# A change to a kernel

A Trainium2 kernel in raw Bass. Each change is traced through the code before it is run; then its result is given, and at the end why.

## The inputs

From the reference program:

~~~python
kernel_name = 'mk_gps_d1_gnn_r8_08c565'
~~~

The reference program's inputs, by name, type and shape:

~~~text
x: float32 [6250, 256]
src: int32 [100000]
dst: int32 [100000]
edge_attr_64: float32 [100000, 64]
node_vec1: float32 [6250, 1]
L0_gnn_W_self: float32 [256, 256]
L0_gnn_W_func: float32 [256, 256]
L0_gnn_W_att: float32 [1, 576]
L0_mix_Wq: float32 [256, 256]
L0_mix_bq: float32 [256]
L0_mix_Wk: float32 [256, 256]
L0_mix_bk: float32 [256]
L0_mix_Wv: float32 [256, 256]
L0_mix_bv: float32 [256]
L0_mix_Wo: float32 [256, 256]
L0_mix_bo: float32 [256]
L0_mix_W1: float32 [256, 1024]
L0_mix_b1: float32 [1024]
L0_mix_W2: float32 [1024, 256]
L0_mix_b2: float32 [256]
L0_mix_ln1_g: float32 [256]
L0_mix_ln1_b: float32 [256]
L0_mix_ln2_g: float32 [256]
L0_mix_ln2_b: float32 [256]
L0_ffn_router_w1: float32 [256, 128]
L0_ffn_router_b1: float32 [128]
L0_ffn_router_w2: float32 [128, 6]
L0_ffn_router_b2: float32 [6]
L0_ffn_expert_w1: float32 [6, 256, 256]
L0_ffn_expert_b1: float32 [6, 256]
L0_ffn_expert_w2: float32 [6, 256, 256]
L0_ffn_expert_b2: float32 [6, 256]
L0_ffn_expert_w3: float32 [6, 256, 256]
L0_ffn_expert_b3: float32 [6, 256]
~~~

## The kernel

This version passes the check below. Parts that the changes do not touch are left out, as marked.

~~~python
from contextlib import ExitStack
import concourse.bass as bass
from concourse import mybir
F32 = mybir.dt.float32
I32 = mybir.dt.int32
U32 = mybir.dt.uint32
BF16 = mybir.dt.bfloat16
F32R = mybir.dt.float32r
ALU = mybir.AluOpType
ACT = mybir.ActivationFunctionType
AX = mybir.AxisListType
N, D = 6250, 256
E, ED = 100000, 64
R = 125
GROUP = 2 * R
GROUPS = N // GROUP
BLOCKS = N // R
PAIRS = E // (2 * R)
STEPS = 450
QS, CS = 75, 6
JS = 2 * CS
LROW = CS * 2 * R
FF = 1024
FC = FF // 128
HEAD = 32
EXPERTS = 6
LO = 128
HIS = -(-N // LO)
# ... lines 29 to 32 left out
BIG = 1e30
BIG = 1e30
EPS = 1e-5
ROUND = 12582912.0
class Own:
    def __init__(self, eng, sem, per, group):
        self.eng, self.sem, self.per, self.group, self.k = eng, sem, per, group, 0
    def did(self, ins):
        ins.then_inc(self.sem, 1)
        self.k += 1
    def settle(self):
        self.eng.wait_ge(self.sem, self.group * self.per + self.k)
    def end(self):
        assert self.k == self.per, (self.k, self.per)
def freed(eng, sem, count):
    if not (isinstance(count, int) and count <= 0):
        eng.wait_ge(sem, count)
def repeated(eng, n, body):
    body(0)
    with eng.Fori(1, n) as i:
        body(i)
def build(nc, x, src, dst, attr, wselfT, wfuncT, wfunc, att_nodes, att_edge, wq, wk, wv, wo, w1, w2,
# ... lines 55 to 57 left out
    with ctx:
        def sb(name, shape, dt=F32, stack=ctx):
            return stack.enter_context(nc.sbuf_tensor(name, shape, dt))
        sems = {}
        def s(name):
            if name not in sems:
                sems[name] = ctx.enter_context(nc.semaphore(name))
# ... lines 65 to 70 stand in the diff
        ew_d = nc.dram_tensor("ew_d", (PAIRS, 2 * R), F32).ap()
        blk_d = nc.dram_tensor("blk_d", (STEPS,), I32).ap()
        lr_d = nc.dram_tensor("lr_d", (QS, 2 * LROW), BF16).ap()
        def rows_of(t, g):
            v = t.rearrange("(g j p) d -> g p j d", j=2, p=R)
            return v[bass.ds(g, 1)].rearrange("g p j d -> (g p) j d")
        ident = sb("ident", [128, 128])
# ... lines 78 to 81 left out
        iota_t = sb("iota_t", [1, PAIRS])
        iota_p = sb("iota_p", [128, 1])
        iota_h = sb("iota_h", [R, HIS])
        ones_row = sb("ones_row", [1, 128])
        rv = sb("rv", [R, 6, D])
        rb2_bc = sb("rb2_bc", [R, EXPERTS])
        awe = sb("awe", [R, ED])
        bq_c = sb("bq_c", [128, 2])
        b1_c = sb("b1_c", [128, FC])
        rb1_c = sb("rb1_c", [128, 1])
        eb_c = sb("eb_c", [128, 2, EXPERTS, 2])
        eb3_s = sb("eb3_s", [EXPERTS, D])
        wself_s = sb("wself_s", [128, 2, D])
        wfunc_s = sb("wfunc_s", [128, 2, D])
        wfuncT_s = sb("wfuncT_s", [128, 2, D])
        rw1_s = sb("rw1_s", [128, 2, 128])
        rw2_s = sb("rw2_s", [128, EXPERTS])
        attn_c = sb("attn_c", [128, 2, 2])
        u_s = sb("u_s", [128, 2, 2])
        a_s = sb("a_s", [R, 2, JS])
        s1_rows = sb("s1_rows", [HIS, LO])
        blk_row = sb("blk_row", [1, STEPS], I32)
        acc = sb("acc", [R, BLOCKS * (D + 1)])
# ... lines 105 to 112 left out
        ew_l, reset, e_l, b_l = early(0), early(1, LROW + 1), early(2), early(4)
        valid, t_l, f_l = early(5), early(6), early(7)
        attr_s = acc[:, 5 * (LROW + 4):5 * (LROW + 4) + 2 * CHUNK * ED].rearrange("p (h k f) -> p h k f", h=2, f=ED)
        ew_n = acc[:, 6 * (LROW + 4) + CHUNK * ED:6 * (LROW + 4) + CHUNK * ED + E // R]
        tabs = sb("tabs", [QS, 8, CS])
        tab_i = sb("tab_i", [QS, 2, CS], I32)
# ... lines 119 to 121 left out
        sm = sb("sm", [QS, 8])
        smr = sb("smr", [1, 12, 92])
        work = sb("work", [128, 16 * 512])
        def w(k, shape, n=1):
            v = work[0:shape[0], 512 * k:512 * (k + n)]
            size = 1
            for a in shape[1:]:
                size *= a
            v = v[:, 0:size]
            if len(shape) == 3:
# ... lines 132 to 143 stand in the diff
        m_q, m_e, m_r, m_n = w(2, [128, 2, GROUP]), w(3, [128, 2, GROUP]), w(4, [128, 2, GROUP]), w(5, [128, 2, GROUP])
# ... lines 145 to 147 left out
        f_x, f_mix, f_an, f_aT = w(2, [R, 2, D]), w(3, [R, 2, D]), w(4, [R, 2, D]), w(5, [128, 2, GROUP])
        f_t, f_x1, f_xT, f_x2 = w(6, [R, 2, D]), w(7, [R, 2, D]), w(8, [128, 2, GROUP]), w(9, [R, 2, D])
# ... lines 150 to 152 left out
        st = sb("st", [R, 2, 6])
        mv = sb("mv", [R, 2, 2])
        lnv = sb("lnv", [R, 2])
        rstd = sb("rstd", [R, 2])
        st2, mv2 = sb("st2", [R, 2, 6]), sb("mv2", [R, 2, 2])
        lnv2, rstd2 = sb("lnv2", [R, 2]), sb("rstd2", [R, 2])
        dn = sb("dn", [R, 3, 2])
# ... lines 160 to 168 left out
        wexpv = wexp[:].rearrange("p (l e c n) -> p l e c n", l=3, e=EXPERTS, c=2)
# ... lines 170 to 174 left out
        wq_s = sb("wq_s", [128, 2, D], stack=place)
        wo_s = sb("wo_s", [128, 2, D], stack=place)
        w1_s = sb("w1_s", [128, 2, FF], stack=place)
        w2_s = sb("w2_s", [128, FC, D], stack=place)
# ... lines 179 to 183 left out
        a_u = sb("a_u", [R, QS, JS], stack=place)
# ... lines 185 to 187 left out
        ring = sb("ring", [R, 2 * CS, D + 1], stack=place)
# ... lines 189 to 195 left out
        bank = [ctx.enter_context(nc.psum_tensor(f"bank{i}", [128, 512], F32)) for i in range(8)]
        def pt(b):
            return bank[b][:, 0:2 * GROUP].rearrange("p (c n) -> p c n", c=2)
        def pr_(b):
            return bank[b][0:R, :].rearrange("p (j n) -> p j n", j=2)
# ... lines 201 to 207 stand in the diff
                sp.dma_start(dst_, src_).then_inc(s(sem), 16)
            with nc.allow_non_contiguous_dma(reason="one index of each pair of edge tiles"):
# ... lines 210 to 240 stand in the diff
            attr_v = attr.rearrange("(p c k) f -> c p k f", p=R, k=CHUNK)
            def pass1(g, more):
                sp.wait_ge(s("p1_xn"), g + 1)
# ... lines 244 to 249 left out
                sp.wait_ge(s("p1_xnT"), g + 1)
# ... lines 251 to 261 left out
            for h in range(2):
                sp.wait_ge(s(f"attr_used{h}"), GROUPS)
            load("ew_out", ew_d.rearrange("t e -> (t e)").rearrange("(p k) -> p k", p=R), ew_n)
            sp.wait_ge(s("p1_s_out"), 32 * GROUPS)
            sp.wait_ge(s("consts"), CONSTS)
            load("s1_in", s1_rows[0:HIS - 1, :], s1_d[0:(HIS - 1) * LO, :].rearrange("(h l) a -> h (l a)", l=LO))
            load("s1_in", s1_rows[HIS - 1:HIS, 0:N - (HIS - 1) * LO], s1_d[(HIS - 1) * LO:N, :].rearrange("n a -> a n"))
# ... lines 269 to 285 stand in the diff
                     xnT_d[bass.ds(g, 1)].rearrange("g p n -> (g p) n"))
                freed(sp, s("m_xb"), g)
                load("m_xn", xn_in, rows_of(xn_rows, g))
            def mix_out(g):
# ... lines 290 to 295 stand in the diff
                    mix_out(i - 1)
            repeated(sp, GROUPS - 1, body)
# ... lines 298 to 308 stand in the diff
            def last_out(g):
                sp.wait_ge(s("f_x2"), EXPERTS * (g + 1))
# ... lines 311 to 317 left out
            sp.wait_ge(s("f_stored"), 16 * GROUPS)
        @block.gpsimd
        def _(pool):
# ... lines 321 to 338 left out
            pool.iota(iota_e[:], [[1, EXPERTS]], base=0, channel_multiplier=0, **iota).then_inc(s("consts"), 1)
            pool.memset(zeros, 0.0).then_inc(s("consts"), 1)
            pool.iota(iota_p[:], [[0, 1]], base=0, channel_multiplier=1, **iota).then_inc(s("consts"), 1)
# ... lines 342 to 348 stand in the diff
                    pool.indirect_dma_start(d_[:, c * 2 * R:(c + 1) * 2 * R], None,
                                            s_.rearrange("(t e) -> t e", e=2 * R), at).then_inc(s("sd_in"), 16)
            pool.wait_ge(s("w_in"), 16 * LOADS_EARLY)
            def body(i):
                own = Own(pool, s("attr_own"), 1, i)
                for h in range(2):
                    pool.wait_ge(s(f"attr_in{h}"), i * 16 + 16)
                    ins = pool.tensor_tensor(attr_s[:, h], attr_s[:, h],
                                             awe[:, None, :].to_broadcast([R, CHUNK, ED]), ALU.mult)
                    if h == 1:
                        ins.then_inc(s("attr_mul1"), 1)
# ... lines 360 to 372 left out
            def body(q):
                for h in range(HS):
                    p = q * HS + h
                    freed(pool, s("selected"), p - HS + 1)
                    pool.tensor_tensor(
# ... lines 378 to 380 left out
                        ALU.subtract).then_inc(s("away"), 1)
# ... lines 382 to 384 left out
            for c in range(CS):
# ... lines 386 to 391 stand in the diff
                    for c in range(CS):
# ... lines 393 to 405 left out
            pool.wait_ge(s("p1_xn_out"), 16 * GROUPS)
            repeated(pool, QS // HS, body)
# ... lines 408 to 419 stand in the diff
        def _(pe):
            def mm(o, l, r, first, last_, **kw):
                return pe.matmul(o, l, r, start=first, stop=last_, **kw)
            pe.wait_ge(s("w_in"), 16 * LOADS_EARLY)
            for c in range(2):
# ... lines 425 to 436 stand in the diff
                pe.wait_ge(s("p1_xn"), g + 1)
# ... lines 438 to 442 left out
                last.then_inc(s("p1_T"), 1)
# ... lines 444 to 475 left out
            pe.wait_ge(s("p1_kv_read"), 2 * GROUPS)
            for a, what in enumerate((src_f, rel_l, hi_l)):
                pe.wait_ge(s("l_done"), a + 1)
                for j in range(JS):
                    last = pe.transpose(bank[1 + 2 * a + j // CS][0:R, (j % CS) * QS:(j % CS + 1) * QS],
                                        what[:, j * R:(j + 1) * R], ident[0:QS, 0:QS])
                    if j % CS == CS - 1:
# ... lines 483 to 499 stand in the diff
                    for j in range(JS):
# ... lines 501 to 503 left out
                    for j in range(JS):
                        last = mm(bank[2 + 2 * h][:, CS * HIS + PART * j:CS * HIS + PART * (j + 1)],
                                  lr_oh[h][0:R, LROW + j * R:LROW + j * R + 128],
                                  s2_p[:, bass.ds(q + j // 2 * QS, 1), :].rearrange("p a k -> p (a k)"), True, True)
# ... lines 508 to 529 stand in the diff
                freed(pe, s("m_min"), 2 * g)
# ... lines 531 to 582 left out
            def body(i, more=True):
# ... lines 584 to 598 left out
                for z in range(2 * CS, 3 * CS):
# ... lines 600 to 609 stand in the diff
                pe.wait_ge(s("f_an"), 2 * (g + 1))
                freed(pe, s("f_aT"), g)
                for c in range(2):
                    for j in range(2):
                        last = pe.transpose(pt(0)[:, c, j * R:(j + 1) * R], f_an[:, j, c * 128:(c + 1) * 128],
# ... lines 615 to 628 stand in the diff
                freed(pe, s("f_xT"), g)
# ... lines 630 to 681 left out
            def layer3(g, e):
                pe.wait_ge(s("f_lo2"), g * 6 + e + 1)
                if e % 2 == 0:
                    freed(pe, s("f_x2"), g * 6 + (e - 1) if e else g * 6)
                else:
                    freed(pe, s("f_x2"), g * 6 + (e - 1))
                h_hi, h_lo = h2_hl[e % 2]
                for j in range(2):
                    f = slice(j * R, (j + 1) * R)
                    for c in range(2):
                        last = exact(pr_(6 + e % 2)[:, j, :], h_lo[:, c, f], h_hi[:, c, f],
                                     w_lo[:, 2, e, c, :], w_hi[:, 2, e, c, :], c == 0, c == 1)
                last.then_inc(s("f_o"), 1)
            def experts(g, between):
# ... lines 696 to 710 left out
                between(gnn)
                layer2(g, 3)
# ... lines 713 to 720 stand in the diff
            pe.wait_ge(s("summed"), STEPS)
# ... lines 722 to 730 left out
        def _(act):
            def ln_rstd(g, var_ready, ln_done, rstd_done, v, l, r):
                act.wait_ge(s(var_ready), g + 1)
                act.activation(l[:], v[:, :, 1], ACT.Ln).then_inc(s(ln_done), 1)
# ... lines 735 to 741 stand in the diff
                act.wait_ge(s("p1_T"), g + 1)
                freed(act, s("p1_kv"), 2 * g)
                freed(act, s("p1_xnT_out"), g * 16)
                act.activation(p_xnT, pt(0), ACT.Copy).then_inc(s("p1_xnT"), 1)
            def p1_c(g):
                act.wait_ge(s("p1_s_ps"), g + 1)
                freed(act, s("p1_s_out"), g * 32)
                act.activation(p_s, bank[1][0:2, 0:GROUP], ACT.Copy).then_inc(s("p1_s"), 1)
            def p1_d(g):
                for j in range(2):
                    act.wait_ge(s("p1_min"), 2 * g + j + 1)
                    act.activation(p_exp[:, j], p_min[:, j], ACT.Exp).then_inc(s("p1_exp"), 1)
# ... lines 754 to 756 left out
            def body(i):
# ... lines 758 to 760 left out
# ... lines 761 to 768 stand in the diff
                act.activation(m_e, m_q, ACT.Exp).then_inc(s("m_exp"), 1)
                freed(act, s("m_phi"), g)
                for o in range(2):
                    act.activation(m_r[:, o], pt(0)[:, o], ACT.Relu, bias=bq_c[:, o:o + 1]).then_inc(s("m_qread"), 1)
            def m_norm(g):
                ln_rstd(GROUPS + g, "var", "ln", "rstd", mv, lnv, rstd)
            def m_turn(g):
                act.wait_ge(s("m_T"), g + 1)
                freed(act, s("m_h"), g * 8)
                act.activation(m_yT, pt(2), ACT.Copy).then_inc(s("m_yT"), 1)
            def m_hidden(g, o2):
                for h in range(2):
# ... lines 781 to 783 left out
                    act.activation(m_h[:, f], bank[5 + h][:, 0:GROUP], ACT.Relu,
                                   bias=b1_c[:, f:f + 1]).then_inc(s("m_hread"), 1)
            def m_norm2(g):
                ln_rstd(g, "m_var2", "m_ln2", "m_rstd2", mv2, lnv2, rstd2)
            def body(i, more=True):
# ... lines 789 to 796 left out
# ... lines 797 to 803 stand in the diff
            body(GROUPS - 1, False)
            m_norm2(GROUPS - 1)
            def f_first(g):
                act.wait_ge(s("f_T"), g + 1)
                freed(act, s("f_gnn"), g)
                act.activation(f_aT, pt(0), ACT.Copy).then_inc(s("f_aT"), 1)
# ... lines 810 to 875 left out
            for l in range(3):
                act.activation(w_hi[:, l], wexpv[:, l], ACT.Copy).then_inc(s("w_hi"), 1)
# ... lines 878 to 882 left out
            repeated(act, GROUPS - 1, body)
            f_experts(GROUPS - 1, lambda f: None)
# ... lines 885 to 898 stand in the diff
                t.settle()
            t.did(v.tensor_scalar(tabs[:, 1, :], tabs[:, 0, :], float(PAIRS - 1), None, ALU.min))
            t.settle()
            t.did(v.tensor_tensor(tabs[:, 2, :], iota_s[:], tabs[:, 1, :], ALU.subtract))
            t.did(v.tensor_copy(tab_i[:, 0, :], tabs[:, 1, :]))
            t.settle()
# ... lines 905 to 954 stand in the diff
                    v.tensor_reduce(ew_n[:, bass.ds((g * 2 + h) * CHUNK, CHUNK)], attr_s[:, h, :, 0:ED // (2 - h)], AX.X,
# ... lines 956 to 964 left out
            v.wait_ge(s("consts"), CONSTS)
# ... lines 966 to 973 left out
            for c in range(CS):
                e_ = slice(c * 2 * R, (c + 1) * 2 * R)
                ins = v.tensor_scalar(rel_l[:, e_], dst_f[:, e_], tabs[:, 4, c:c + 1], None, ALU.subtract)
# ... lines 977 to 994 left out
            def parts(whole, part, sem):
                for k in range(PART):
                    v.tensor_copy(part(k), whole(0)).then_inc(s(sem), 1)
                    if k < PART - 1:
                        v.wait_ge(s(sem), k + 1)
                        t.did(v.tensor_copy(whole(1), part(k)))
# ... lines 1001 to 1011 stand in the diff
            def select(i, h):
                own = Own(v, s("sel_own"), 4 * HS, i)
                own.k = 4 * h
                n = i * HS + h
                v.wait_ge(s("lr_used"), n + 1)
# ... lines 1017 to 1058 left out
            def affine(own, z, mv_, rstd_, gain, bias, o, last_sem):
                for j in range(2):
                    own.did(v.tensor_scalar(z[:, j], z[:, j], mv_[:, j, 0:1], rstd_[:, j:j + 1], ALU.subtract, ALU.mult))
                own.settle()
# ... lines 1063 to 1078 stand in the diff
                own.did(v.tensor_scalar(m_q, pt(1), 1e-6, None, ALU.add))
                own.settle()
                own.did(v.reciprocal(m_q, m_q))
                own.settle()
                freed(v, s("m_o_ps"), g)
                v.tensor_tensor(m_e, pt(2), m_q, ALU.mult).then_inc(s("m_att"), 1)
                own.end()
            def m_project(g):
                own = Own(v, s("mb_own"), 7, g)
                v.wait_ge(s("m_xn"), 16 * (g + 1))
                freed(v, s("m_T"), g)
                v.tensor_tensor(m_z, xn_in, rv[:, 0:1, :].to_broadcast([R, 2, D]), ALU.add).then_inc(s("m_xb"), 1)
                v.wait_ge(s("m_xb"), g + 1)
                v.wait_ge(s("m_o_ps"), g + 1)
                v.tensor_tensor(m_z, pr_(1), m_z, ALU.add).then_inc(s("m_z"), 1)
                v.wait_ge(s("m_z"), g + 1)
                statistics(own, m_z, st, mv).then_inc(s("var"), 1)
                v.wait_ge(s("rstd"), GROUPS + g + 1)
                affine(own, m_z, mv, rstd, 1, 2, m_y, "m_y")
                own.end()
# ... lines 1099 to 1119 left out
            x_.settle()
# ... lines 1121 to 1129 stand in the diff
            x_.did(v.tensor_tensor(e_l, e_l, valid, ALU.mult))
            x_.did(v.tensor_scalar(t_l, valid, BIG, -BIG, ALU.mult, ALU.add))
# ... lines 1132 to 1143 stand in the diff
            v.tensor_copy(sm[:, 3:4], dst_f[:, 0:1]).then_inc(s("summary"), 1)
            v.tensor_copy(sm[:, 4:5], dst_f[:, LROW - 1:LROW]).then_inc(s("summary"), 1)
            v.wait_ge(s("soft_ps"), 2)
# ... lines 1147 to 1160 left out
            x_.settle()
# ... lines 1162 to 1179 stand in the diff
                q = i * HS + z // CS
                for k in range(2):
                    at = lambda a: a[:, bass.ds(q, 1), 2 * (z % CS) + k:2 * (z % CS) + k + 1].rearrange("p a b -> p (a b)")
                    v.tensor_scalar(onehot[:, 2 * (z % CS) + k, :], iota_r[:], at(a_rel), at(a_p), ALU.is_equal,
                                    ALU.mult).then_inc(s("onehot"), 1)
# ... lines 1185 to 1197 left out
            def body(i, more=True):
# ... lines 1199 to 1206 left out
                steps(i, 1)
# ... lines 1208 to 1221 stand in the diff
            v.wait_ge(s("summed"), STEPS)
            v.memset(lg[:], -BIG).then_inc(s("pads"), 1)
            v.memset(pr[:], -1.0).then_inc(s("pads"), 1)
            v.wait_ge(s("pads"), 2)
            def f_mean(g):
# ... lines 1227 to 1237 left out
                for j in range(2):
                    a = acc[:].rearrange("p (g j n) -> p g j n", j=2, n=D + 1)[:, bass.ds(g, 1), j, 0:D]
                    v.tensor_scalar(f_an[:, j], a.rearrange("p g n -> p (g n)"), dn[:, 0, j:j + 1], None,
                                    ALU.mult).then_inc(s("f_an"), 1)
# ... lines 1242 to 1248 stand in the diff
                                       ALU.add).then_inc(s("f_r"), 1)
# ... lines 1250 to 1252 left out
                v.scalar_tensor_tensor(f_x1, f_t, 0.0, f_x, ALU.max, ALU.add).then_inc(s("f_x1"), 1)
                v.wait_ge(s("f_x1"), g + 1)
                statistics(own, f_x1, st, mv).then_inc(s("var"), 1)
                own.end()
            def f_rows2(g):
                v.wait_ge(s("rstd"), 2 * GROUPS + g + 1)
# ... lines 1259 to 1322 left out
            def f_add(g, e):
                v.wait_ge(s("f_o"), g * 6 + e + 1)
                if e:
                    v.wait_ge(s("f_x2"), g * 6 + e)
                for j in range(2):
                    ins = v.scalar_tensor_tensor(f_x2[:, j], pr_(6 + e % 2)[:, j], wt[:, j, e:e + 1], f_x2[:, j],
                                                 ALU.mult, ALU.add)
                ins.then_inc(s("f_x2"), 1)
            def f_experts(g, between):
# ... lines 1332 to 1348 left out
                f_low1(g, 5)
# ... lines 1350 to 1357 stand in the diff
            f_mean(0)
            for l in range(3):
                v.wait_ge(s("w_hi"), l + 1)
                v.tensor_tensor(w_lo[:, l], wexpv[:, l], w_hi[:, l].bitcast(F32), ALU.subtract).then_inc(s("w_lo"), 1)
# ... lines 1362 to 1370 left out
def lay_out(i):
# ... lines 1372 to 1375 left out
    return dict(
        x=a["x"], src=a["src"], dst=a["dst"], attr=a["edge_attr_64"],
        wselfT=c(a["L0_gnn_W_self"].T), wfuncT=c(a["L0_gnn_W_func"].T), wfunc=a["L0_gnn_W_func"],
        att_nodes=c(a["L0_gnn_W_att"][0, :2 * D].reshape(2, 2, 128).transpose(2, 1, 0)),
        att_edge=c(a["L0_gnn_W_att"][:, 2 * D:]),
        wq=a["L0_mix_Wq"], wk=a["L0_mix_Wk"], wv=a["L0_mix_Wv"], wo=a["L0_mix_Wo"], w1=a["L0_mix_W1"], w2=a["L0_mix_W2"],
        bq=col(a["L0_mix_bq"]), b1=col(a["L0_mix_b1"]),
        bkv=c(np.concatenate([a["L0_mix_bk"], a["L0_mix_bv"]])[None]),
        rowvecs=c(np.stack([a["L0_mix_" + k] for k in ("bo", "ln1_g", "ln1_b", "b2", "ln2_g", "ln2_b")])),
        rw1=a["L0_ffn_router_w1"], rb1=col(a["L0_ffn_router_b1"]), rw2=a["L0_ffn_router_w2"], rb2=a["L0_ffn_router_b2"][None],
        ew1=a["L0_ffn_expert_w1"], ew2=a["L0_ffn_expert_w2"], ew3=a["L0_ffn_expert_w3"],
        eb1=c(a["L0_ffn_expert_b1"].reshape(EXPERTS, 2, 128).transpose(2, 0, 1)),
        eb2=c(a["L0_ffn_expert_b2"].reshape(EXPERTS, 2, 128).transpose(2, 0, 1)), eb3=a["L0_ffn_expert_b3"],
# ... lines 1389 to 1400 left out
~~~

## The check

Each version is built for the chip and then run in the instruction-level simulator with its race detector on. The run must end, and the outputs must be finite and agree with the reference within bounds. A version can fail by a data race, a semaphore race, a deadlock, NaN or inf, wrong values, a read of memory that it has not written, or a refusal by the build. The simulator fills memory that was never written with NaN and refuses most reads of bytes that still belong to an earlier tile.

## Change 1, to the kernel above

~~~diff
--- before.py
+++ after.py
@@ -65,6 +65,7 @@
             return sems[name]
         xn_rows = nc.dram_tensor("xn_rows", (N, D), F32).ap()
         xnT_d = nc.dram_tensor("xnT_d", (GROUPS, 128, 2 * GROUP), F32).ap()
+        self_rows = nc.dram_tensor("self_rows", (N, D), F32).ap()
         mix_rows = nc.dram_tensor("mix_rows", (N, D), F32).ap()
         s1_d = nc.dram_tensor("s1_d", (N, 1), F32).ap()
         s2_d = nc.dram_tensor("s2_d", (1, N), F32).ap()
@@ -132,12 +133,14 @@
                 v = v.rearrange("p (a b) -> p a b", a=shape[1])
             return v
         xn_in, xnT_in = w(0, [R, 2, D]), w(1, [128, 2, GROUP])
+        f_self = w(0, [R, 2, D])
         p_x, p_xn, p_xnT = w(2, [R, 2, D]), w(3, [R, 2, D]), w(4, [128, 2, GROUP])
         p_s = w(5, [2, GROUP])
         p_k, p_min, p_exp, p_phi = w(6, [R, 2, D]), w(7, [R, 2, D]), w(8, [R, 2, D]), w(9, [R, 2, D])
         p_v = [w(10, [R, 2, 129]), w(11, [R, 2, 129])]
         wkv_s, bkv_bc, zeros = w(12, [128, 2, 2 * D], 2), w(14, [R, 2 * D]), w(15, [128, 260])
         tab_t = w(10, [1, 2, PAIRS], 2)
+        l_self = w(2, [R, 2, D])
         away, sel = w(6, [R, HS, JS * HIS], 4), w(10, [R, JS, HIS], 2)
         s2_t = w(12, [R, 2, CS * QS], 2)
         s1_t = w(14, [128, 2, HIS])
@@ -201,7 +204,7 @@
         def apart(eng, name):
             eng.sem_inc(s(name), 1)
         block = ctx.enter_context(nc.Block())
-        LOADS_EARLY, LOADS_LATE, CONSTS = 27, 3 * EXPERTS, 8
+        LOADS_EARLY, LOADS_MIX, LOADS_LATE, CONSTS = 6, 21, 3 * EXPERTS, 8
         @block.sync
         def _(sp):
             def load(sem, dst_, src_):
@@ -210,31 +213,31 @@
                 load("dlast_in", dlast[:], dst.rearrange("(t e) -> t e", e=2 * R)[:, 2 * R - 1:2 * R]
                      .rearrange("t e -> e t"))
             cols = lambda t: t.rearrange("(c p) n -> p c n", p=128)
+            load("p1_x", p_x, rows_of(x, 0))
             load("w_in", wfunc_s[:], cols(wfunc))
             load("w_in", attn_c[:], att_nodes)
-            load("p1_x", p_x, rows_of(x, 0))
             load("w_in", wkv_s[:, :, 0:D], cols(wk))
             load("w_in", wkv_s[:, :, D:2 * D], cols(wv))
             load("w_in", bkv_bc, bkv.to_broadcast([R, 2 * D]))
-            load("w_in", wq_s[:], cols(wq))
-            load("w_in", wo_s[:], cols(wo))
-            load("w_in", w1_s[:], cols(w1))
-            load("w_in", w2_s[:], cols(w2))
-            load("w_in", bq_c[:], bq)
-            load("w_in", b1_c[:], b1)
             load("w_in", awe[:], att_edge.to_broadcast([R, ED]))
-            load("w_in", rb2_bc[:], rb2.to_broadcast([R, EXPERTS]))
-            load("w_in", rb1_c[:], rb1)
+            load("w2_in", wq_s[:], cols(wq))
+            load("w2_in", wo_s[:], cols(wo))
+            load("w2_in", w1_s[:], cols(w1))
+            load("w2_in", w2_s[:], cols(w2))
+            load("w2_in", bq_c[:], bq)
+            load("w2_in", b1_c[:], b1)
+            load("w2_in", rb2_bc[:], rb2.to_broadcast([R, EXPERTS]))
+            load("w2_in", rb1_c[:], rb1)
             for k in range(6):
-                load("w_in", rv[:, k, :], rowvecs[k:k + 1, :].to_broadcast([R, D]))
-            load("w_in", eb_c[:, 0], eb1)
-            load("w_in", eb_c[:, 1], eb2)
-            load("w_in", eb3_s[:], eb3)
-            load("w_in", wself_s[:], cols(wselfT))
-            load("w_in", wfuncT_s[:], cols(wfuncT))
-            load("w_in", rw1_s[:], cols(rw1))
-            load("w_in", rw2_s[:], rw2)
-            sp.wait_ge(s("tab_done"), 1)
+                load("w2_in", rv[:, k, :], rowvecs[k:k + 1, :].to_broadcast([R, D]))
+            load("w2_in", eb_c[:, 0], eb1)
+            load("w2_in", eb_c[:, 1], eb2)
+            load("w2_in", eb3_s[:], eb3)
+            load("w2_in", wself_s[:], cols(wselfT))
+            load("w2_in", wfuncT_s[:], cols(wfuncT))
+            load("w2_in", rw1_s[:], cols(rw1))
+            load("w2_in", rw2_s[:], rw2)
+            sp.wait_ge(s("tab_v"), 2)
             load("blk_out", blk_d.rearrange("(q c) -> q c", c=CS), tab_i[:, 1, :])
             sp.wait_ge(s("blk_out"), 16)
             load("blk_in", blk_row[:], blk_d[None, :])
@@ -269,17 +272,23 @@
             sp.wait_ge(s("lr_done"), 2)
             load("lr_out", lr_d, lr_l.rearrange("p a e -> p (a e)"))
             sp.wait_ge(s("lr_out"), 16)
+            def self_out(i):
+                sp.wait_ge(s("l_self"), i + 1)
+                load("self_out", rows_of(self_rows, i), l_self)
+            sp.wait_ge(s("p1_xn_out"), 16 * GROUPS)
+            sp.wait_ge(s("p1_xnT_out"), 16 * GROUPS)
             def body(i):
                 for h in range(HS):
                     freed(sp, s("lr_oh"), i * HS + h - HS + 1)
                     load(f"lr_in{h}", lr_bc[h], lr_d[bass.ds(i * HS + h, 1)].to_broadcast([128, 2 * LROW]))
+                freed(sp, s("l_self_ps"), i)
+                load("self_in", xnT_in.rearrange("p c n -> p (c n)"),
+                     xnT_d[bass.ds(i, 1)].rearrange("g p n -> (g p) n"))
+                if not isinstance(i, int):
+                    self_out(i - 1)
             repeated(sp, QS // HS, body)
-            sp.wait_ge(s("lr_used"), QS)
-            for l, t in enumerate((ew1, ew2, ew3)):
-                for e in range(EXPERTS):
-                    load("wexp_in", wexpv[:, l, e], cols(t[e]))
-            sp.wait_ge(s("p1_xn_out"), 16 * GROUPS)
-            sp.wait_ge(s("p1_xnT_out"), 16 * GROUPS)
+            self_out(GROUPS - 1)
+            sp.wait_ge(s("l_self_ps"), GROUPS)
             def mix_in(g):
                 freed(sp, s("m_q"), g)
                 load("m_xnT", xnT_in.rearrange("p c n -> p (c n)"),
@@ -290,6 +299,10 @@
                 sp.wait_ge(s("m_out"), g + 1)
                 load("m_stored", rows_of(mix_rows, g), m_o)
             mix_in(0)
+            sp.wait_ge(s("lr_used"), QS)
+            for l, t in enumerate((ew1, ew2, ew3)):
+                for e in range(EXPERTS):
+                    load("wexp_in", wexpv[:, l, e], cols(t[e]))
             def body(i):
                 mix_in(i + 1)
                 if not isinstance(i, int):
@@ -298,11 +311,10 @@
             mix_out(GROUPS - 2)
             mix_out(GROUPS - 1)
             sp.wait_ge(s("m_stored"), 16 * (GROUPS + 1))
+            sp.wait_ge(s("self_out"), 16 * GROUPS)
             def last_in(g):
-                freed(sp, s("f_gnn"), g)
-                load("f_xnT", xnT_in.rearrange("p c n -> p (c n)"),
-                     xnT_d[bass.ds(g, 1)].rearrange("g p n -> (g p) n"))
                 freed(sp, s("f_x1"), g)
+                load("f_rows", f_self, rows_of(self_rows, g))
                 load("f_rows", xn_in, rows_of(xn_rows, g))
                 load("f_rows", f_x, rows_of(x, g))
                 load("f_rows", f_mix, rows_of(mix_rows, g))
@@ -342,7 +354,7 @@
             pool.iota(iota_h[:], [[1, HIS]], base=0, channel_multiplier=0, **iota).then_inc(s("consts"), 1)
             pool.memset(s1_rows[:], 0.0).then_inc(s("consts"), 1)
             pool.memset(ring[:, :, D:D + 1], 1.0).then_inc(s("consts"), 1)
-            pool.wait_ge(s("tab_done"), 1)
+            pool.wait_ge(s("tab_v"), 2)
             for c in range(CS):
                 at = bass.IndirectOffsetOnAxis(ap=tab_i[:, 0, c:c + 1], axis=0)
                 for d_, s_ in ((src_i, src), (dst_i, dst)):
@@ -386,6 +398,10 @@
                 pool.indirect_dma_start(ew_l[:, c * 2 * R:(c + 1) * 2 * R], None, ew_d,
                                         bass.IndirectOffsetOnAxis(ap=tab_i[:, 0, c:c + 1], axis=0)
                                         ).then_inc(s("ew_in"), 16)
+            pool.wait_ge(s("soft_v"), 3)
+            for k0, k1 in ((0, 2), (3, 5)):
+                pool.memset(acc[:, k0 * (LROW + 4):k1 * (LROW + 4)], 0.0).then_inc(s("soft_in"), 1)
+            pool.memset(acc[:, 7 * (LROW + 4):], 0.0).then_inc(s("soft_in"), 1)
             def body(i):
                 for h in range(HS):
                     q = i * HS + h
@@ -408,12 +424,16 @@
             def body(g):
                 pool.wait_ge(s("f_an"), 2 * (g + 1))
                 freed(pool, s("f_T1"), g)
-                pool.wait_ge(s("f_rows"), 48 * (g + 1))
+                pool.wait_ge(s("f_rows"), 64 * (g + 1))
                 apart(pool, "past")
                 for j in range(2):
                     pool.tensor_scalar(f_t[:, j], xn_in[:, j], dn[:, 2, j:j + 1], None, ALU.mult).then_inc(s("f_pre"), 1)
+                    pool.tensor_scalar(f_self[:, j], f_self[:, j], dn[:, 1, j:j + 1], None,
+                                       ALU.mult).then_inc(s("f_pre"), 1)
                 pool.tensor_tensor(f_x, f_x, xn_in, ALU.add).then_inc(s("f_pre"), 1)
-                pool.wait_ge(s("f_pre"), 4 * g + 3)
+                pool.wait_ge(s("f_pre"), 7 * g + 4)
+                pool.tensor_tensor(f_t, f_t, f_self, ALU.add).then_inc(s("f_pre"), 1)
+                pool.wait_ge(s("f_pre"), 7 * g + 5)
                 pool.tensor_tensor(f_x, f_x, f_mix, ALU.add).then_inc(s("f_pre"), 1)
             repeated(pool, GROUPS, body)
         @block.tensor
@@ -425,12 +445,12 @@
                 for o in range(2):
                     last = mm(bank[0][:, 2 * c:2 * c + 2], wfunc_s[:, o, c * 128:(c + 1) * 128],
                               attn_c[:, o, :], o == 0, o == 1)
-            last.then_inc(s("u_ps"), 1)
-            pe.wait_ge(s("e_row"), 1)
-            mm(bank[1][0:QS, 0:PAIRS], ones_row[:, 0:QS], tab_t[:, 1, :], True, True).then_inc(s("e_bc"), 1)
-            pe.wait_ge(s("tab_done"), 1)
+            last.then_inc(s("tab_ps"), 1)
+            pe.wait_ge(s("tab_v"), 1)
+            mm(bank[1][0:QS, 0:PAIRS], ones_row[:, 0:QS], tab_t[:, 1, :], True, True).then_inc(s("tab_ps"), 1)
+            pe.wait_ge(s("tab_v"), 2)
             pe.wait_ge(s("ident_done"), 1)
-            pe.wait_ge(s("u_done"), 1)
+            pe.wait_ge(s("tab_v"), 3)
             pe.wait_ge(s("consts"), CONSTS)
             mm(bank[7][:, 0:258], zeros[:, 0:128], zeros[:, 0:258], True, False, skip_group_check=True)
             def transposes(g):
@@ -483,17 +503,27 @@
                         last.then_inc(s("a_ps"), 1)
             pe.wait_ge(s("s1_in"), 32)
             pe.wait_ge(s("kvbd"), 4)
-            pe.transpose(bank[7][:, 0:HIS], s1_rows[:], ident[0:HIS, 0:HIS]).then_inc(s("s1_ps"), 1)
+            pe.transpose(bank[7][:, 0:HIS], s1_rows[:], ident[0:HIS, 0:HIS]).then_inc(s("look_ps"), 1)
             pe.wait_ge(s("s2_in"), 16 * CS)
             pe.wait_ge(s("p1_xnT"), GROUPS)
             for c in range(CS):
                 last = pe.transpose(bank[0][0:R, c * QS:(c + 1) * QS], s2_rows[:, c * R:(c + 1) * R], ident[0:QS, 0:QS])
-            last.then_inc(s("s2_ps"), 1)
+            last.then_inc(s("look_ps"), 1)
             pe.wait_ge(s("a_done"), 6)
             pe.wait_ge(s("s1_parts"), PART)
             pe.wait_ge(s("s2_parts"), PART)
+            pe.wait_ge(s("w2_in"), 16 * LOADS_MIX)
+            def self_part(g):
+                pe.wait_ge(s("self_in"), 16 * (g + 1))
+                freed(pe, s("l_self"), g)
+                for j in range(2):
+                    for c in range(2):
+                        last = mm(pr_(0)[:, j, :], xnT_in[:, c, j * R:(j + 1) * R], wself_s[:, c, :], c == 0, c == 1)
+                last.then_inc(s("l_self_ps"), 1)
             def body(i):
                 for h in range(HS):
+                    if h == 1:
+                        self_part(i)
                     q = i * HS + h
                     pe.wait_ge(s("lr_oh"), q + 1)
                     freed(pe, s("selected"), q - HS + 1)
@@ -508,22 +538,7 @@
                     last.then_inc(s("lr_used"), 1)
             repeated(pe, QS // HS, body)
             pe.wait_ge(s("selected"), QS)
-            for j in range(JS):
-                last = pe.transpose(bank[j // 4][0:QS, (j % 4) * R:(j % 4 + 1) * R], a_u[:, :, j], ident[0:R, 0:R])
-            last.then_inc(s("soft_ps"), 1)
-            pe.wait_ge(s("summary"), 5)
-            for k in range(5):
-                last = mm(bank[3][0:1, k * QS:(k + 1) * QS], sm[:, k:k + 1], ident[0:QS, 0:QS], True, True)
-            last.then_inc(s("soft_ps"), 1)
-            pe.wait_ge(s("soft_v"), 1)
-            mm(bank[4][0:QS, 0:1], smr[0:1, 5, 0:QS], ones_row[:, 0:1], True, True)
-            mm(bank[4][0:QS, 1:2], smr[0:1, 6, 0:QS], ones_row[:, 0:1], True, True).then_inc(s("soft_ps"), 1)
-            pe.wait_ge(s("soft_v"), 3)
-            for j in range(JS):
-                last = pe.transpose(bank[5 + j // CS][0:R, (j % CS) * QS:(j % CS + 1) * QS], t_l[:, j * R:(j + 1) * R],
-                                    ident[0:QS, 0:QS])
-            last.then_inc(s("soft_ps"), 1)
-            pe.wait_ge(s("soft_v"), 4)
+            pe.wait_ge(s("l_self"), GROUPS)
             def queries(g):
                 pe.wait_ge(s("m_xnT"), 16 * (g + 1))
                 freed(pe, s("m_qread"), 2 * g)
@@ -600,10 +615,27 @@
                     step(i, z)
                 if more:
                     turn(i + 1)
+            for j in range(JS):
+                last = pe.transpose(bank[j // 4][0:QS, (j % 4) * R:(j % 4 + 1) * R], a_u[:, :, j], ident[0:R, 0:R])
+            last.then_inc(s("soft_ps"), 1)
+            pe.wait_ge(s("soft_v"), 1)
             queries(0)
             attention(0)
+            pe.wait_ge(s("summary"), 5)
+            for k in range(5):
+                last = mm(bank[3][0:1, k * QS:(k + 1) * QS], sm[:, k:k + 1], ident[0:QS, 0:QS], True, True)
+            last.then_inc(s("soft_ps"), 1)
+            pe.wait_ge(s("soft_v"), 2)
+            mm(bank[4][0:QS, 0:1], smr[0:1, 5, 0:QS], ones_row[:, 0:1], True, True)
+            mm(bank[4][0:QS, 1:2], smr[0:1, 6, 0:QS], ones_row[:, 0:1], True, True).then_inc(s("soft_ps"), 1)
             project(0)
+            pe.wait_ge(s("soft_v"), 4)
+            for j in range(JS):
+                last = pe.transpose(bank[5 + j // CS][0:R, (j % CS) * QS:(j % CS + 1) * QS], t_l[:, j * R:(j + 1) * R],
+                                    ident[0:QS, 0:QS])
+            last.then_inc(s("soft_ps"), 1)
             turn(0)
+            pe.wait_ge(s("soft_v"), 5)
             repeated(pe, GROUPS - 1, body)
             body(GROUPS - 1, False)
             def agg_turn(g):
@@ -615,14 +647,11 @@
                                             ident[0:R, 0:R])
                 last.then_inc(s("f_T"), 1)
             def gnn(g):
-                pe.wait_ge(s("f_xnT"), 16 * (g + 1))
                 pe.wait_ge(s("f_aT"), g + 1)
                 freed(pe, s("f_start"), 2 * g)
                 for j in range(2):
                     for c in range(2):
-                        mm(pr_(2)[:, j, :], xnT_in[:, c, j * R:(j + 1) * R], wself_s[:, c, :], c == 0, False)
-                    for c in range(2):
-                        last = mm(pr_(2)[:, j, :], f_aT[:, c, j * R:(j + 1) * R], wfuncT_s[:, c, :], False, c == 1)
+                        last = mm(pr_(2)[:, j, :], f_aT[:, c, j * R:(j + 1) * R], wfuncT_s[:, c, :], c == 0, c == 1)
                 last.then_inc(s("f_gnn"), 1)
             def norm_turn(g):
                 pe.wait_ge(s("f_xn1"), 2 * (g + 1))
@@ -713,8 +742,8 @@
                 layer1(g, 5)
                 layer2(g, 4)
                 layer3(g, 2)
+                layer3(g, 3)
                 layer2(g, 5)
-                layer3(g, 3)
                 layer3(g, 4)
                 between(norm_turn)
                 layer3(g, 5)
@@ -735,7 +764,6 @@
                 act.wait_ge(s(ln_done), g + 1)
                 act.activation(r[:], l[:], ACT.Exp, scale=-0.5).then_inc(s(rstd_done), 1)
             act.preload_act_table_set("natural_log_exp_and_others")
-            act.wait_ge(s("w_in"), 16 * LOADS_EARLY)
             def p1_a(g):
                 ln_rstd(g, "var", "ln", "rstd", mv, lnv, rstd)
             def p1_b(g):
@@ -761,8 +789,6 @@
                 p1_c(i + 1)
             repeated(act, GROUPS - 1, body)
             p1_d(GROUPS - 1)
-            act.wait_ge(s("soft_v"), 2)
-            act.activation(t_l, e_l, ACT.Exp).then_inc(s("p_exp"), 1)
             def m_queries(g):
                 act.wait_ge(s("m_min"), 2 * (g + 1))
                 freed(act, s("m_o_ps"), g)
@@ -797,7 +823,15 @@
                 if more:
                     m_norm(i + 1)
                     m_turn(i + 1)
+            def self_copy(i):
+                act.wait_ge(s("l_self_ps"), i + 1)
+                freed(act, s("self_out"), 16 * i)
+                act.activation(l_self, pr_(0), ACT.Copy).then_inc(s("l_self"), 1)
+            repeated(act, GROUPS, self_copy)
+            act.wait_ge(s("w2_in"), 16 * LOADS_MIX)
             m_queries(0)
+            act.wait_ge(s("soft_v"), 3)
+            act.activation(t_l, e_l, ACT.Exp).then_inc(s("p_exp"), 1)
             m_norm(0)
             m_turn(0)
             repeated(act, GROUPS - 1, body)
@@ -885,14 +919,52 @@
         @block.vector
         def _(v):
             t = Own(v, s("tab_own"), 0, 0)
+            def statistics(own, z, st_, mv_):
+                for j in range(2):
+                    own.did(v.bn_stats(st_[:, j, :], z[:, j, :]))
+                own.settle()
+                apart(v, "past")
+                for j in range(2):
+                    own.did(v.bn_aggr(mv_[:, j, :], st_[:, j, :]))
+                own.settle()
+                return v.tensor_scalar(mv_[:, :, 1], mv_[:, :, 1], EPS, None, ALU.add)
+            def p1_norm(g):
+                own = Own(v, s("p1a_own"), 4, g)
+                v.wait_ge(s("p1_x"), 16 * (g + 1))
+                statistics(own, p_x, st, mv).then_inc(s("var"), 1)
+                v.wait_ge(s("rstd"), g + 1)
+                freed(v, s("p1_T"), g)
+                freed(v, s("p1_xn_out"), 16 * g)
+                for j in range(2):
+                    ins = v.tensor_scalar(p_xn[:, j], p_x[:, j], mv[:, j, 0:1], rstd[:, j:j + 1], ALU.subtract, ALU.mult)
+                ins.then_inc(s("p1_xn"), 1)
+                own.end()
+            def p1_kv(g):
+                own = Own(v, s("p1b_own"), 2, g)
+                for j in range(2):
+                    v.wait_ge(s("p1_kv"), 2 * g + j + 1)
+                    own.did(v.tensor_tensor(p_k[:, j], bank[2 + j][0:R, 0:D], bkv_bc[:, 0:D], ALU.add))
+                    freed(v, s("p1_sum"), 2 * g)
+                    v.tensor_tensor(p_v[j][:, :, 0:128],
+                                    bank[2 + j][0:R, D:2 * D].rearrange("p (c n) -> p c n", c=2),
+                                    bkv_bc[:, D:2 * D].rearrange("p (c n) -> p c n", c=2),
+                                    ALU.add).then_inc(s("p1_kv_read"), 1)
+                    own.settle()
+                    v.tensor_scalar(p_min[:, j], p_k[:, j], 0.0, None, ALU.min).then_inc(s("p1_min"), 1)
+                for j in range(2):
+                    v.wait_ge(s("p1_exp"), 2 * g + j + 1)
+                    v.scalar_tensor_tensor(p_phi[:, j], p_k[:, j], 0.0, p_exp[:, j], ALU.max,
+                                           ALU.add).then_inc(s("p1_phi"), 1)
+                own.end()
             v.wait_ge(s("dlast_in"), 16)
             v.wait_ge(s("iota_tabs"), 3)
             t.did(v.tensor_scalar(tab_t[:, 0, :], dlast[:], -float((R - 1) // 2), 1.0 / R, ALU.add, ALU.mult))
             t.settle()
             t.did(v.tensor_scalar(tab_t[:, 1, :], tab_t[:, 0, :], ROUND, -ROUND, ALU.add, ALU.add))
             t.settle()
-            v.tensor_tensor(tab_t[:, 1, :], tab_t[:, 1, :], iota_t[:], ALU.add).then_inc(s("e_row"), 1)
-            v.wait_ge(s("e_bc"), 1)
+            v.tensor_tensor(tab_t[:, 1, :], tab_t[:, 1, :], iota_t[:], ALU.add).then_inc(s("tab_v"), 1)
+            p1_norm(0)
+            v.wait_ge(s("tab_ps"), 2)
             for c in range(CS):
                 t.did(v.tensor_scalar(junk[0:QS, 0:PAIRS], bank[1][0:QS, 0:PAIRS], iota_s[:, c:c + 1], 0.0,
                                       ALU.is_lt, ALU.add, accum_out=tabs[:, 0, c:c + 1]))
@@ -905,50 +977,12 @@
             t.did(v.tensor_scalar(tabs[:, 3, :], tabs[:, 2, :], float(BLOCKS - 1), None, ALU.min))
             t.did(v.tensor_scalar(tabs[:, 4, :], tabs[:, 2, :], float(R), None, ALU.mult))
             t.settle()
-            v.tensor_copy(tab_i[:, 1, :], tabs[:, 3, :]).then_inc(s("tab_done"), 1)
-            v.wait_ge(s("u_ps"), 1)
-            v.tensor_copy(u_s[:].rearrange("p c k -> p (c k)"), bank[0][:, 0:4]).then_inc(s("u_done"), 1)
+            v.tensor_copy(tab_i[:, 1, :], tabs[:, 3, :]).then_inc(s("tab_v"), 1)
+            v.wait_ge(s("tab_ps"), 1)
+            v.tensor_copy(u_s[:].rearrange("p c k -> p (c k)"), bank[0][:, 0:4]).then_inc(s("tab_v"), 1)
             v.memset(p_v[0][:, :, 128:129], 1.0).then_inc(s("v_ones"), 1)
             v.memset(p_v[1][:, :, 128:129], 1.0).then_inc(s("v_ones"), 1)
             v.wait_ge(s("w_in"), 16 * LOADS_EARLY)
-            def statistics(own, z, st_, mv_):
-                for j in range(2):
-                    own.did(v.bn_stats(st_[:, j, :], z[:, j, :]))
-                own.settle()
-                apart(v, "past")
-                for j in range(2):
-                    own.did(v.bn_aggr(mv_[:, j, :], st_[:, j, :]))
-                own.settle()
-                return v.tensor_scalar(mv_[:, :, 1], mv_[:, :, 1], EPS, None, ALU.add)
-            def p1_norm(g):
-                own = Own(v, s("p1a_own"), 4, g)
-                v.wait_ge(s("p1_x"), 16 * (g + 1))
-                statistics(own, p_x, st, mv).then_inc(s("var"), 1)
-                v.wait_ge(s("rstd"), g + 1)
-                freed(v, s("p1_T"), g)
-                freed(v, s("p1_xn_out"), 16 * g)
-                for j in range(2):
-                    ins = v.tensor_scalar(p_xn[:, j], p_x[:, j], mv[:, j, 0:1], rstd[:, j:j + 1], ALU.subtract, ALU.mult)
-                ins.then_inc(s("p1_xn"), 1)
-                own.end()
-            def p1_kv(g):
-                own = Own(v, s("p1b_own"), 2, g)
-                for j in range(2):
-                    v.wait_ge(s("p1_kv"), 2 * g + j + 1)
-                    own.did(v.tensor_tensor(p_k[:, j], bank[2 + j][0:R, 0:D], bkv_bc[:, 0:D], ALU.add))
-                    freed(v, s("p1_sum"), 2 * g)
-                    v.tensor_tensor(p_v[j][:, :, 0:128],
-                                    bank[2 + j][0:R, D:2 * D].rearrange("p (c n) -> p c n", c=2),
-                                    bkv_bc[:, D:2 * D].rearrange("p (c n) -> p c n", c=2),
-                                    ALU.add).then_inc(s("p1_kv_read"), 1)
-                    own.settle()
-                    v.tensor_scalar(p_min[:, j], p_k[:, j], 0.0, None, ALU.min).then_inc(s("p1_min"), 1)
-                for j in range(2):
-                    v.wait_ge(s("p1_exp"), 2 * g + j + 1)
-                    v.scalar_tensor_tensor(p_phi[:, j], p_k[:, j], 0.0, p_exp[:, j], ALU.max,
-                                           ALU.add).then_inc(s("p1_phi"), 1)
-                own.end()
-            p1_norm(0)
             def p1_edges(g):
                 for h in range(2):
                     v.wait_ge(s(f"attr_mul{h}"), g + 1)
@@ -1001,11 +1035,11 @@
                         t.settle()
                         t.did(v.tensor_tensor(whole(0), whole(0), whole(1), ALU.subtract))
                         t.settle()
-            v.wait_ge(s("s1_ps"), 1)
+            v.wait_ge(s("look_ps"), 1)
             t.did(v.tensor_copy(s1_t[:, 0, :], bank[7][:, 0:HIS]))
             t.settle()
             parts(lambda k: s1_t[:, k, :], lambda k: s1_p[:, k, :], "s1_parts")
-            v.wait_ge(s("s2_ps"), 1)
+            v.wait_ge(s("look_ps"), 2)
             t.did(v.tensor_copy(s2_t[:, 0, :], bank[0][0:R, 0:CS * QS]))
             t.settle()
             parts(lambda k: s2_t[:, k, :], lambda k: s2_p[:, :, k], "s2_parts")
@@ -1063,16 +1097,20 @@
                 own.did(v.tensor_tensor(z, z, rv[:, gain:gain + 1, :].to_broadcast([R, 2, D]), ALU.mult))
                 own.settle()
                 v.tensor_tensor(o, z, rv[:, bias:bias + 1, :].to_broadcast([R, 2, D]), ALU.add).then_inc(s(last_sem), 1)
-            def m_queries(g):
+            def m_clip(g):
                 v.wait_ge(s("m_q"), g + 1)
                 freed(v, s("m_exp"), g)
                 for o in range(2):
                     v.tensor_scalar(m_q[:, o], pt(0)[:, o], bq_c[:, o:o + 1], 0.0, ALU.add,
                                     ALU.min).then_inc(s("m_min"), 1)
+            def m_sum(g):
                 v.wait_ge(s("m_exp"), g + 1)
                 v.wait_ge(s("m_qread"), 2 * g + 2)
                 freed(v, s("m_nd"), g)
                 v.tensor_tensor(m_n, m_e, m_r, ALU.add).then_inc(s("m_phi"), 1)
+            def m_queries(g):
+                m_clip(g)
+                m_sum(g)
             def m_attention(g):
                 own = Own(v, s("ma_own"), 2, g)
                 v.wait_ge(s("m_nd"), g + 1)
@@ -1121,9 +1159,14 @@
             x_.did(v.tensor_scalar(reset[:, 1:LROW], reset[:, 1:LROW], -BIG, None, ALU.mult))
             v.wait_ge(s("soft_ps"), 1)
             v.wait_ge(s("ew_in"), 16 * CS)
+            v.wait_ge(s("w2_in"), 16 * LOADS_MIX)
             for k in range(3):
                 a, b = 4 * R * k, min(4 * R * (k + 1), LROW)
-                x_.did(v.tensor_tensor(t_l[:, a:b], bank[k][0:QS, 0:b - a], ew_l[:, a:b], ALU.add))
+                ins = v.tensor_tensor(t_l[:, a:b], bank[k][0:QS, 0:b - a], ew_l[:, a:b], ALU.add)
+                if k < 2:
+                    x_.did(ins)
+            ins.then_inc(s("soft_v"), 1)
+            v.wait_ge(s("soft_v"), 1)
             x_.settle()
             x_.did(v.scalar_tensor_tensor(e_l, t_l, 0.01, t_l, ALU.mult, ALU.max))
             x_.settle()
@@ -1132,12 +1175,14 @@
             x_.settle()
             x_.did(v.tensor_tensor(e_l, e_l, t_l, ALU.add))
             x_.settle()
-            def scans(first, last_):
+            m_clip(0)
+            def scans(first, last_, between=lambda: None):
                 x_.did(v.tensor_tensor_scan(f_l, reset[:, 0:LROW], e_l, first, ALU.add, ALU.max))
+                between()
                 x_.settle()
                 x_.did(v.tensor_tensor_scan(b_l[:, ::-1], reset[:, LROW:0:-1], f_l[:, ::-1], last_, ALU.add, ALU.max))
                 x_.settle()
-            scans(-BIG, -BIG)
+            scans(-BIG, -BIG, lambda: m_sum(0))
             v.tensor_copy(sm[:, 0:1], f_l[:, LROW - 1:LROW]).then_inc(s("summary"), 1)
             v.tensor_copy(sm[:, 1:2], b_l[:, 0:1]).then_inc(s("summary"), 1)
             v.tensor_tensor(sm[:, 2:3], dst_f[:, 0:1], dst_f[:, LROW - 1:LROW], ALU.is_equal).then_inc(s("summary"), 1)
@@ -1162,18 +1207,19 @@
             x_.did(v.tensor_tensor_scan(row(5, 1, QS), row(9, 1, QS), row(0, 0, QS - 1), -BIG, ALU.add, ALU.max))
             v.tensor_tensor_scan(smr[:, 6, QS - 2::-1], smr[:, 10, QS - 1:0:-1], smr[:, 1, QS - 1:0:-1], -BIG,
                                  ALU.add, ALU.max).then_inc(s("soft_v"), 1)
+            m_attention(0)
             v.wait_ge(s("soft_ps"), 3)
             x_.did(v.tensor_copy(sm[:, 5:7], bank[4][0:QS, 0:2]))
             x_.settle()
             scans(sm[:, 5:6], sm[:, 6:7])
             v.tensor_tensor(e_l, e_l, b_l, ALU.subtract).then_inc(s("soft_v"), 1)
+            m_project(0)
             v.wait_ge(s("p_exp"), 1)
             v.tensor_tensor(t_l, t_l, valid, ALU.mult).then_inc(s("soft_v"), 1)
             v.wait_ge(s("soft_ps"), 4)
             for a in range(2):
                 x_.did(v.tensor_copy(a_p[:, :, CS * a:CS * a + CS].rearrange("p q j -> p j q"),
                                      bank[5 + a][0:R, 0:CS * QS].rearrange("p (j q) -> p j q", q=QS)))
-            x_.did(v.memset(acc[:], 0.0))
             v.memset(mark[:], 0.0).then_inc(s("soft_v"), 1)
             x_.settle()
             def one_hot(i, z):
@@ -1208,14 +1254,15 @@
                 if more:
                     m_project(i + 1)
                 steps(i, 2)
-            v.wait_ge(s("soft_v"), 4)
+            v.wait_ge(s("soft_v"), 5)
             v.memset(mark[:], 0.0).then_inc(s("m_stored"), 16)
             v.wait_ge(s("blk_in"), 16)
             for z in range(CS):
                 one_hot(0, z)
-            m_queries(0)
-            m_attention(0)
-            m_project(0)
+            x_.did(v.memset(acc[:, 2 * (LROW + 4):3 * (LROW + 4)], 0.0))
+            x_.did(v.memset(acc[:, 5 * (LROW + 4):7 * (LROW + 4)], 0.0))
+            x_.settle()
+            v.wait_ge(s("soft_in"), 3)
             repeated(v, GROUPS - 1, body)
             body(GROUPS - 1, False)
             m_last(GROUPS - 1)
@@ -1242,7 +1289,7 @@
                 own.end()
             def f_rows1(g):
                 own = Own(v, s("fb_own"), 5, g)
-                v.wait_ge(s("f_pre"), 4 * (g + 1))
+                v.wait_ge(s("f_pre"), 7 * (g + 1))
                 v.wait_ge(s("f_gnn"), g + 1)
                 own.did(v.scalar_tensor_tensor(f_t[:, 0], pr_(2)[:, 0], dn[:, 1, 0:1], f_t[:, 0], ALU.mult, ALU.add))
                 v.scalar_tensor_tensor(f_t[:, 1], pr_(2)[:, 1], dn[:, 1, 1:2], f_t[:, 1], ALU.mult,
@@ -1350,8 +1397,8 @@
                 between(f_rows2)
                 f_low2(g, 4)
                 f_add(g, 2)
+                f_add(g, 3)
                 f_low2(g, 5)
-                f_add(g, 3)
                 between(f_low0)
                 f_add(g, 4)
                 f_add(g, 5)
~~~

### Trace

1. Hunks in order.
 - New DRAM `self_rows`.
 - Aliases `f_self = w(0, ...)` and `l_self = w(2, ...)` in `work`.
 - Load counts become 6 on `w_in` and 21 on `w2_in`; sp loads are reordered, and `tab_done`, `e_row`, `u_done` become `tab_v`.
 - sp: `self_in`/`self_out` traffic in the lookup loop; expert loads after `mix_in(0)`; `last_in` loads four tensors on `f_rows`.
 - pool: three memsets of `acc` on `soft_in`; the last pass has 7 `f_pre` increments.
 - PE: `tab_ps`, `look_ps`, `self_part` in bank 0; softmax steps interleaved with group 0 of the mix; `gnn` loses its self term; `layer3(g, 3)` moves up.
 - act: `self_copy`, moved Exp, `w2_in` wait.
 - vector: `p1_norm(0)` earlier; `m_queries` split; `soft_v` renumbered to 5; `acc` cleared in parts; `f_pre` and `f_add` changes.

2. Load counts. `w_in` takes wfunc, attn, wk, wv, bkv, awe: 6, so waits for 96 match. `w2_in` takes wq, wo, w1, w2, bq, b1, rb2, rb1 (8), six `rv` rows (14), eb1, eb2, eb3 (17), wself, wfuncT, rw1, rw2 (21). Are the late weights read before a wait? `wself_s` is read after PE's `w2_in` wait, `bq_c` after vector's wait ahead of `m_clip(0)`, and act waits before `m_queries(0)`. Closed.

3. Table semaphores. Vector alone raises `tab_v`: e_row (1), the `tab_i` copy (2), `u_s` (3). PE waits 1, then 2 and 3. PE alone raises `tab_ps`: 1 after u, 2 after the broadcast. Could the early `p1_norm(0)` hang? It needs `p1_x` 16, loaded ahead of the weights, and `rstd` 1 from act, which no longer waits on `w_in`. `freed` with 0 emits nothing. `p_x` in w(2) and `p_xn` in w(3) miss `tab_t` in w(10..11). Closed.

4. Lookup loop. `freed(pe, s("l_self"), g)` orders bank 0, and `QS // HS` trips equal GROUPS if HS is 3; the line defining HS is left out. Trip 0: sp loads `xnT_in` (self_in 16), PE raises l_self_ps to 1, act copies bank 0 into w(2) and raises l_self to 1. Trip 1: sp issues the next load after l_self_ps 1, then `self_out(0)`; act waits `self_out` 16 before rewriting w(2). Trip 12: act waits 192, the twelve earlier stores. Trip 24: act waits `self_out` 384, and `self_out(24)` is issued after the loop. No cycle of waits appears. Bank 0 was earlier read by the `s2_t` copy, and PE waits `s2_parts` first. Closed inside the loop.

5. Who waits for the last store of w(2)? `self_out(24)` reads `l_self`, and sp goes on to `sp.wait_ge(s("l_self_ps"), GROUPS)`, already met, and `mix_in(0)`. The store's completion, `self_out` 400, is first waited for in `sp.wait_ge(s("self_out"), 16 * GROUPS)` after the whole mix. Meanwhile `m_clip(0)` writes `m_q = w(2, [128, 2, GROUP])`, the same bytes, after `m_q` 1. That follows from `m_xnT` 16, the completion of another DMA. The Trainium skill's page on DMA says that nothing but the completion semaphore orders DMAs, even on one queue, so a read of w(2) by the store is formally unordered with the vector write. In time the store has long head start, so its visible effect may be nil, but no printed wait orders it.

6. Softmax interleave. `soft_v` goes: 1 after the `t_l` adds, 2 after the `smr` scan, 3 after `e_l - b_l`, 4 after `t_l * valid`, 5 after `mark`. PE `queries(0)` writes bank 0 after soft_v 1, when banks 0 to 2 have been read. `m_clip(0)` needs only `queries(0)`. Act's Exp into m_e gives `m_sum(0)` inside the first scan, then PE's attention, then summary 5, soft_v 2, project, all produced before they are required. Act waits soft_v 3, which vector raises before `m_project(0)` needs `rstd`. PE waits soft_v 4 after `project(0)`, which vector reaches after `m_project(0)` and p_exp. No cycle.

7. Clearing `acc`. At soft_v 3, slots 0, 1, 4 and 7 (`ew_l`, `reset`, `b_l`, `f_l`) have had their last reads; pool clears 0-1, 3-4 and 7 up. Slot 2 (`e_l`, read by act's Exp, waited by p_exp) and slots 5-6 (`valid`, and `t_l`, which PE reads, waited by soft_ps 4) are cleared by vector. The union covers the tensor, and `soft_in` 3 precedes the first step. What lives in slot 3 is on a left-out line. Closed as far as printed.

8. Expert order. PE `layer3(g, 3)` waits f_lo2 6g+4 and f_x2 6g+2, and vector's `f_add(g, 2)`, `f_add(g, 3)` now precede `f_low2(g, 5)`. Matching reorder on both sides; no cycle shown.

9. The last pass. Where does `f_self` live? `xn_in, xnT_in = w(0, [R, 2, D]), w(1, [128, 2, GROUP])` and `f_self = w(0, [R, 2, D])`. Function `w` takes columns 512*k on, and 2*256 = 512 floats fill the slot: partitions 0..124, columns 0..511 for both. They are the same bytes. `last_in(0)` issues `load("f_rows", f_self, rows_of(self_rows, g))` and at once `load("f_rows", xn_in, rows_of(xn_rows, g))`. Between them is no wait; both raise `f_rows`. Two DMA writes to the same bytes are unordered by the DMA page cited in step 5. This holds for every group.

10. Could a later line make the alias harmless? Pool waits f_rows 64, all four loads. Then j = 0: `f_t[:, 0]` takes w(0) times dn[2], and `f_self[:, 0]` overwrites w(0) with dn[1] times itself. `pool.tensor_tensor(f_x, f_x, xn_in, ALU.add)` next reads w(0), already scaled, with no wait after those writes; then `f_t + f_self` adds another multiple of the same rows. Only one of the self rows and the normalized rows can survive in w(0), so the sums are wrong under any order. The count is sound: 4 + 1 + 1 + 1 = 7, waits 7g+4 and 7g+5, vector waits 7(g+1).

11. Weighing. The certain fault is the shared slot w(0): two unordered DMA writes by `last_in`, followed by pool reads of overwritten rows. Wrong values would follow if the run went on, but the race detector meets the overlapping accesses first. The unwaited last `self_out` store against `m_q` is an earlier possible race of the same kind. No hang, build refusal or unwritten read was found ahead of these. The forecast is a data race.

Verdict before the run: it fails with a data race (chance of passing: 3 in 100).

### Result

The version failed with a data race.

~~~text
RaceCondition: Single-core race (core 0)
WRITE(work) without proper synchronization with prior op WRITE(work) that updates f_rows to 16, but this WRITE only waited on f_rows >= 0. Both are SDMA packets (numbered per (queue, engine) ring, over the whole run, in the order their producers registered them): prior is packets on HWDGE queue of SP (qSPDynamicHW) engines 0,1,2,3,4 (#427 on engine 0); current is packets on HWDGE queue of SP (qSPDynamicHW) engines 0,1,2,3,4 (#428 on engine 0): same ring (engine 0), but no packet from #427 up to (not including) #428 carries DMB or WB, and a bit on the later packet itself orders nothing before i [cut]
Prior Instruction I-275 :  SP DMACopy wait:S[self_out]>=400 out=[dt.float32@work_set:[[8192, 125], [256, 2], [1, 256]]] in=[dt.float32@self_rows_set:[[256, 125], [32000, 2], [1, 256]]] queue=qSPDynamicHW mode=Copy oob_is_err=True cce_op=AluOpType.bypass single_packet=False ant_dge_precooked=True  update:S[f_rows]+=16
Current Instruction I-276 :  SP DMACopy out=[dt.float32@work_set:[[8192, 125], [256, 2], [1, 256]]] in=[dt.float32@xn_rows_set:[[256, 125], [32000, 2], [1, 256]]] queue=qSPDynamicHW mode=Copy oob_is_err=True cce_op=AluOpType.bypass single_packet=False ant_dge_precooked=True  update:S[f_rows]+=16
~~~

## Trying a fix

Step 9 found it: I-275 fills `f_self` from `self_rows`, I-276 fills `xn_in` from `xn_rows`, both in `w(0)`. SP issues #428 behind #427 with `f_rows` waited only to 0. Separate storage is needed, since step 10 needs both; `w(1)` is free after the mix.

~~~diff
--- before.py
+++ after.py
@@ -134,5 +134,5 @@
             return v
         xn_in, xnT_in = w(0, [R, 2, D]), w(1, [128, 2, GROUP])
-        f_self = w(0, [R, 2, D])
+        f_self = w(1, [R, 2, D])
         p_x, p_xn, p_xnT = w(2, [R, 2, D]), w(3, [R, 2, D]), w(4, [128, 2, GROUP])
         p_s = w(5, [2, GROUP])
~~~

Slot 1 held `xnT_in`, whose last-pass load and reads the change removed; 512 columns fit it exactly. The mix's last read precedes `m_out`, which SP awaits through `mix_out`, and `f_x1` frees the slot between groups because vector first waits 7 `f_pre` per group. The four loads then have separate slots and both factors survive. The remaining risk is a fault later in the last pass, in the new pool counts or expert order, which the race hid. Chance of passing: 88 in 100.

The patched version passed the check.

The run confirms that separate storage removes the race and that the last pass then gives values within bounds; the patched version was not run on a chip. The patch cures the fault, adds no wait and gives up no part of the change. That `w(1)` is free "after the mix" rests partly on aliases and mix code in left-out lines; the pass bears it out.

## Why change 1 failed

The deciding rule is on the Trainium skill's DMA page: within one queue of one engine, a later descriptor's completion shows that an earlier one has finished reading, not writing. Two writes of the same bytes from SP's queue therefore need a wait between them that shows the first one's write complete, such as one for its full count.

Before the change the self term came from `xnT_in`, in a slot apart from `xn_in`, so the last pass never loaded two operands into one slot.

A chip would be harmed, since one slot cannot hold both operands; the run stopped at the race, so it showed no wrong values.

The trace in hindsight. Step 9 decided it, and step 10 holds too. Step 5 is false in "no printed wait orders it" and "nothing but the completion semaphore orders DMAs". Within one ring a later packet's write comes after an earlier packet's read. The last `self_out` store only reads `w(2)`; with 125 rows it uses engines 0 to 4, and the 128-row `m_xnT` load uses all 16, so `m_xnT` 16 covers it before `m_q` is written.

Step 11 repeats the error: "an earlier possible race". The patched version keeps those lines and passes.

Step 4 rested on HS being 3, a left-out line; step 7 left slot 3 open. The pass shows that neither failed in the simulator.

To carry over. When a change adds a buffer as an alias of a shared scratch tile, check each alias's slot against every other operand loaded or read in the same stage. For two DMAs on one ring with no wait between them, separate an earlier read, which a later packet's write comes after, from an earlier write, which the ring leaves unordered.
